# A change to a kernel

A Trainium2 kernel in raw Bass. Each change is traced through the code before it is run; then its result is given, and at the end why.

## The inputs

The reference program's inputs, by name, type and shape:

~~~text
x: float32 [16, 256, 128]
ctx_1024: float32 [16, 64, 128]
L0_xattn_Wq: float32 [128, 128]
L0_xattn_bq: float32 [128]
L0_xattn_Wk: float32 [128, 128]
L0_xattn_bk: float32 [128]
L0_xattn_Wv: float32 [128, 128]
L0_xattn_bv: float32 [128]
L0_xattn_Wo: float32 [128, 128]
L0_xattn_bo: float32 [128]
L0_ffn_Wr: float32 [128, 8]
L0_ffn_br: float32 [8]
L0_ffn_W1: float32 [8, 128, 512]
L0_ffn_b1: float32 [8, 512]
L0_ffn_W2: float32 [8, 512, 128]
L0_ffn_b2: float32 [8, 128]
~~~

## The kernel

This version passes the check below. Parts that the changes do not touch are left out, as marked.

~~~python
import numpy as np
import concourse.bass as bass
from concourse import mybir
from contextlib import ExitStack
F32 = mybir.dt.float32
F32R = mybir.dt.float32r
U32 = mybir.dt.uint32
ALU = mybir.AluOpType
ACT = mybir.ActivationFunctionType
AX_X = mybir.AxisListType.X
P = 128
HEADS = 16
SLOTS = 4
EPS = 1e-5
_WIDTHS = [("ident", P), ("wq_t", P), ("wk_t", P), ("wr", 8), ("bq_col", 1), ("bk_col", 1), ("head_mask", SLOTS),
           ("half_mask", 2), ("max_rows", 2), ("v_fill", 32), ("wv_t", P), ("wo_t", P),
           ("bv_rep", P), ("bo_row", P), ("br_row", 8)]
COL = {}
_at = 0
for _name, _w in _WIDTHS:
    COL[_name] = (_at, _at + _w)
    _at += _w
CONST_W = _at
FIRST_W = COL["wv_t"][0]
def xattn_moe_kernel(nc, x, ctx_t, consts, experts, out):
    B, TOK, D = x.shape
    KEYS = ctx_t.shape[2]
    QT = TOK // P
    HD = D // HEADS
    FC = 4
    F = FC * P
    NE = experts.shape[0]
    HALF = P // 2
    GROUPS = 4
    PAIRS = HEADS // 2
    SCALE = 1.0 / float(np.sqrt(np.float32(HD)))
    assert D == P and QT == 2 and 2 * KEYS == P and HD == 8 and SLOTS == 4 and B == 16
    with ExitStack() as ctx:
        def sb(name, shape, dt=F32):
            return ctx.enter_context(nc.sbuf_tensor(name, shape, dt))
        def psum(name):
            return ctx.enter_context(nc.psum_tensor(name, [P, 2, TOK], F32))
        def sem(name):
            return ctx.enter_context(nc.semaphore(name))
        QB = 3
# ... lines 46 to 48 left out
        minus_half = sb("minus_half", [P, QT])
        minus_one = sb("minus_one", [P, QT])
        eps_sb = sb("eps_sb", [P, QT])
        zeros = sb("zeros", [P, TOK])
        table_in = sb("table_in", [P, QT])
        stats1 = sb("stats1", [P, 2, QT, 6])
        mv1 = sb("mv1", [P, B, QT, 2])
        rstd1 = sb("rstd1", [P, B, QT, 1])
        ve1 = sb("ve1", [P, B, QT, 1])
        nm1 = sb("nm1", [P, B, QT, 1])
        shift1 = sb("shift1", [P, B, QT, 1])
        stats2 = sb("stats2", [P, 2, QT, 6])
        mv2 = sb("mv2", [P, 2, QT, 2])
        rstd2 = sb("rstd2", [P, 2, QT, 1])
        ve2 = sb("ve2", [P, 2, QT, 1])
        xn1 = sb("xn1", [P, B, QT, D])
        xn1_t = sb("xn1_t", [P, TOK])
        q_parts = sb("q_parts", [P, 2, 2, TOK], F32R)
        q_stack = sb("q_stack", [P, QB, SLOTS, TOK], F32R)
        k_parts = sb("k_parts", [P, 2, B * KEYS], F32R)
        k_stack = sb("k_stack", [P, SLOTS, B * KEYS])
        k_all = sb("k_all", [P, SLOTS, B * KEYS], F32R)
        k_diag = sb("k_diag", [P, SLOTS, B, 2, KEYS], F32R)
        v_all = sb("v_all", [P, B, PAIRS, 2 * HD, 2])
        negmax = sb("negmax", [P, 2, QT, HEADS])
        negmax_t = sb("negmax_t", [HEADS, 2, TOK], F32R)
        probs_t = sb("probs_t", [P, PAIRS, TOK])
        heads_sb = sb("heads_sb", [P, 2, TOK])
        numer = sb("numer", [P, 2, TOK])
        denom = sb("denom", [P, 2, TOK])
        inv_sum = sb("inv_sum", [P, TOK])
        attn_t = sb("attn_t", [P, TOK])
        bo_all = sb("bo_all", [P, D])
        x_bo = sb("x_bo", [P, 2, QT, D])
        x1 = sb("x1", [P, 4, QT, D])
        x1_b2 = sb("x1_b2", [P, 2, QT, D])
        xn2 = sb("xn2", [P, 2, QT, D])
        xn2_t = sb("xn2_t", [P, 3, TOK])
        tok_sum = sb("tok_sum", [P, 2])
        route = sb("route", [1, NE])
        route_top = sb("route_top", [1, 8])
        expert_id = sb("expert_id", [1, 2, 8], U32)
        EW = F + FC + F + D
        ew = sb("ew", [P, 3, EW])
        hid_t = sb("hid_t", [P, 2, FC, TOK])
        y_sb = sb("y_sb", [P, 2, QT, D])
        bank_a, bank_b, bank_c, bank_d, bank_e, bank_f, bank_g, bank_q = [psum(f"bank_{k}") for k in "abcdefgq"]
        MAX_BANK = [bank_a, bank_b, bank_c, bank_d]
        SCORE_BANK = [bank_e, bank_f, bank_a, bank_b]
        UP_BANK = [bank_c, bank_d]
        def const(name):
            a, b = COL[name]
            return cst[:, a:b]
        def const_col(name, k):
            a = COL[name][0] + k
            return cst[:, a:a + 1]
        def b1_of(par, c):
            return ew[:, par, F + c:F + c + 1]
        def w2_of(par, c):
            return ew[:, par, F + FC + c * D:F + FC + (c + 1) * D]
        def b2_of(par):
            return ew[:, par, F + FC + F:EW]
        def flat(bank):
            return bank.rearrange("p a t -> p (a t)")
        XLOADS = [0, 1, 2, 4, 10, B]
        PIECE = 4
        CLOADS = [0, 4, 8, B]
        STATS_AT = {-3: (0,), -2: (1,), 0: (2, 3), 1: (4, 5), 2: (6, 7), **{t: (t + 5,) for t in range(3, B - 5)}}
        SCALE_AT = {-3: ((0, 1),), -2: ((1, 2),), 0: ((2, 3),), 1: ((3, 4),), 2: ((4, 6),), 3: ((6, 8),),
                    **{t: ((t + 4, t + 5),) for t in range(4, B - 4)}}
        XN_AT = {1: (3,), 2: (4,), 3: (5,), 4: (6, 7), **{t: (t + 3,) for t in range(5, B - 3)}}
        LATE = 1
        ENDING = 2
        VLATE = 4
        FILLERS = {3: 2}
        RAMP = 5
        def late(n):
            return n < LATE
        def ending(n):
            return n >= ENDING
        ON_DVE = 2
        x_in = [sem(f"x_in{k}") for k in range(len(XLOADS) - 1)]
        cst_in = [sem(f"cst_in{k}") for k in range(2)]
        ctx_in = [sem(f"ctx_in{k}") for k in range(len(CLOADS) - 1)]
        kstack_in = [sem(f"kstack_in{k}") for k in range(3)]
        qstack_in = [sem(f"qstack_in{k}") for k in range(QB)]
        max_in = [sem(f"max_in{k}") for k in range(QB)]
        up_in = [sem(f"up_in{k}") for k in range(3)]
        down_in = [sem(f"down_in{k}") for k in range(3)]
        y_out = [sem(f"y_out{k}") for k in range(2)]
        numer_in = sem("numer_in")
        denom_in = sem("denom_in")
        qzero_done = sem("qzero_done")
        qzero_pool = sem("qzero_pool")
        klo_done = sem("klo_done")
        kall_dve = sem("kall_dve")
        kzero_dve = sem("kzero_dve")
        xn1_dve = sem("xn1_dve")
        bo_done = sem("bo_done")
        st1_raw = sem("st1_raw")
        st1_done = sem("st1_done")
        max_done = sem("max_done")
        qlo_done = sem("qlo_done")
        inv_done = sem("inv_done")
        x1_done = sem("x1_done")
        st2_raw = sem("st2_raw")
        st2_done = sem("st2_done")
        route_done = sem("route_done")
        top_done = sem("top_done")
        id_done = sem("id_done")
        y_done = sem("y_done")
        khi_done = sem("khi_done")
        kall_act = sem("kall_act")
        v_act = sem("v_act")
        xn1_act = sem("xn1_act")
        xn1t_done = sem("xn1t_done")
        qhi_done = sem("qhi_done")
        maxt_done = sem("maxt_done")
        hid_done = sem("hid_done")
        exp_done = sem("exp_done")
        heads_out = sem("heads_out")
        xn2t_done = sem("xn2t_done")
        k_proj = sem("k_proj")
        v_proj = sem("v_proj")
        bv_proj = sem("bv_proj")
        tr1_done = sem("tr1_done")
        q_proj = sem("q_proj")
        smax_done = sem("smax_done")
        tmax_done = sem("tmax_done")
        s_done = sem("s_done")
        pv_done = sem("pv_done")
        o_proj = sem("o_proj")
        tr2_done = sem("tr2_done")
        logit_done = sem("logit_done")
        up_done = sem("up_done")
        down_done = sem("down_done")
        zeros_set = sem("zeros_set")
        half_set = sem("half_set")
        kzero_pool = sem("kzero_pool")
        nm1_done = sem("nm1_done")
        shift1_done = sem("shift1_done")
        kdiag_done = sem("kdiag_done")
        vfill_done = sem("vfill_done")
        ve1_done = sem("ve1_done")
        rstd1_done = sem("rstd1_done")
        ve2_done = sem("ve2_done")
        rstd2_done = sem("rstd2_done")
        xn2_done = sem("xn2_done")
# ... lines 197 to 200 left out
        STEPS = range(-3, B + 6)
        def maxt_bank(n):
            return bank_d if n < RAMP else bank_f
        LAST = B - 1
        def due(t, k):
            return [n for n in range(B) if n + k - (n == LAST and k >= 2) == t]
        def split2(n):
            return max(n + 1 - (B - 2), 0)
        def up_bank(n, half):
            return (bank_a, bank_b)[half] if n == LAST else UP_BANK[half]
        def down_bank(n):
            return bank_e if n == LAST else bank_g
        def live(n):
            return 0 <= n < B
        KGROUPS = [(0, PIECE), (PIECE, 2 * PIECE), (2 * PIECE, B)]
        def k_bank(g):
            return flat(bank_f) if g == 2 else bank_g[:, 1, :]
        def k_cols(g):
            return slice(KGROUPS[g][0] * KEYS, KGROUPS[g][1] * KEYS)
        def v_bank(c):
            return bank_g[:, c // 3, :]
        def cols_of(c):
            return slice(c * PIECE * KEYS, (c + 1) * PIECE * KEYS)
        block = ctx.enter_context(nc.Block())
        @block.sync
        def _(sp):
            def load_x(k):
                a, b = XLOADS[k], XLOADS[k + 1]
                sp.dma_start(x_sb[:, a:b], x[a:b].rearrange("b (p q) d -> p b q d", q=QT)).then_inc(x_in[k], 16)
# ... lines 230 to 233 left out
            def stack_k(g):
                cols = k_cols(g)
                if g == 0:
                    sp.wait_ge(kzero_dve, 1)
                else:
                    sp.wait_ge(kzero_pool, 1)
                sp.wait_ge(khi_done, g + 1)
                for row in range(2):
                    sp.dma_start(k_stack[row::4, :, cols], k_parts[:, 0, cols].bitcast(F32)
                                 ).then_inc(kstack_in[g], 16)
                sp.wait_ge(klo_done, g + 1)
                sp.dma_start(k_stack[2::4, :, cols], k_parts[:, 1, cols].bitcast(F32)).then_inc(kstack_in[g], 16)
            def stack_q_high(n):
                buf = n % QB
                sp.wait_ge(qhi_done, n + 1)
                if n <= 1:
                    sp.wait_ge(qzero_done, n + 1)
                if n == 2:
                    sp.wait_ge(qzero_pool, 1)
                if n >= QB:
                    sp.wait_ge(s_done, GROUPS * (n - QB + 1))
                for row in (0, 2):
                    sp.dma_start(q_stack[row::4, buf].bitcast(F32), q_parts[:, n % 2, 0, :].bitcast(F32)
                                 ).then_inc(qstack_in[buf], 16)
            def stack_q_low(n):
                buf = n % QB
                sp.wait_ge(qlo_done, n + 1)
                sp.dma_start(q_stack[1::4, buf].bitcast(F32), q_parts[:, n % 2, 1, :].bitcast(F32)
                             ).then_inc(qstack_in[buf], 16)
            def stack_max(n):
                buf = n % QB
                sp.wait_ge(maxt_done, n + 1)
                if n >= QB:
                    sp.wait_ge(s_done, GROUPS * (n - QB + 1))
                sp.dma_start(q_stack[3::32, buf].bitcast(F32), negmax_t[:, n % 2, :].bitcast(F32)
                             ).then_inc(max_in[buf], 16)
            def split_heads(n):
                sp.wait_ge(heads_out, n + 1)
                if n >= 2:
                    sp.wait_ge(inv_done, n - 1)
                sp.dma_start(denom[:, n % 2], heads_sb[1::2]).then_inc(denom_in, 16)
                if n >= 2:
                    sp.wait_ge(attn_done, n - 1)
                sp.dma_start(numer[:, n % 2], heads_sb[0::2]).then_inc(numer_in, 16)
            def load_expert(n):
                buf = n % 3
                sp.wait_ge(id_done, n + 1)
                if n >= 3:
                    sp.wait_ge(down_done, n - 2)
                    sp.wait_ge(x1b2_done, n - 2)
                e = sp.value_load(expert_id[0:1, n % 2, 0:1], min_val=0, max_val=NE - 1)
                for a, b, landed in ((0, F + FC, up_in), (F + FC, EW, down_in)):
                    sp.dma_start(ew[:, buf, a:b], experts[bass.ds(e, 1), :, a:b].rearrange("o p c -> p (o c)")
                                 ).then_inc(landed[buf], 16)
            def store_y(n):
                par = n % 2
                sp.wait_ge(y_done, n + 1)
                sp.dma_start(out[n:n + 1].rearrange("b (p q) d -> p (b q d)", q=QT),
                             y_sb[:, par].rearrange("p q d -> p (q d)")).then_inc(y_out[par], 16)
            for t in STEPS:
                for n in due(t, 6):
                    store_y(n)
                if live(t - 2) and t - 2 < LAST:
                    split_heads(t - 2)
                if live(t + 1) and t < RAMP:
                    stack_q_high(t + 1)
                for n in due(t, 4):
# ... lines 301 to 304 left out
                if live(t):
                    stack_max(t)
                if live(t + 1) and t >= RAMP:
                    stack_q_high(t + 1)
                if live(t + 1):
# ... lines 310 to 325 left out
        def _(pool):
# ... lines 327 to 331 left out
            def zero_q():
                nc.gpsimd.memset(q_stack[:, 2].bitcast(F32), 0.0).then_inc(qzero_pool, 1)
            def scale1(a, b):
                group = slice(a, b)
                def like(c):
                    return c[:].unsqueeze(1).unsqueeze(3).to_broadcast([P, b - a, QT, 1])
# ... lines 338 to 350 left out
            def norm2(n):
# ... lines 352 to 359 left out
                if n >= 2:
                    pool.wait_ge(tr2_done, n - 1)
                for q in range(1 if split2(n) else QT):
                    nc.gpsimd.tensor_scalar(xn2[:, par, q, :], x1[:, n % 4, q, :], mv2[:, par, q, 0:1],
                                            rstd2[:, par, q, :], ALU.subtract, ALU.mult).then_inc(xn2_done, 1)
            def diag_k(c, h):
                some = slice(PIECE * c, PIECE * (c + 1))
                pool.wait_ge(kstack_in[min(c, 2)], 16 * 3)
                nc.gpsimd.tensor_scalar(k_diag[:, :, some, h, :],
                                        k_stack[:, :, cols_of(c)].rearrange("p s (b k) -> p s b k", k=KEYS),
                                        const_col("half_mask", h), const_col("max_rows", h), ALU.mult, ALU.add
                                        ).then_inc(kdiag_done, 1)
            def fill_v(c):
                mine = v_all[:, PIECE * c:PIECE * (c + 1)].rearrange("p b c r k -> p (b c) (r k)")
                nc.gpsimd.tensor_copy(mine, const("v_fill").unsqueeze(1).to_broadcast([P, PIECE * PAIRS, 32])
                                      ).then_inc(vfill_done, 1)
            def add_bo(n):
                if n == 0:
                    pool.wait_ge(bo_done, 1)
                if n >= 2:
                    pool.wait_ge(x1_done, n - 1)
                nc.gpsimd.tensor_tensor(x_bo[:, n % 2], x_sb[:, n],
                                        bo_all[:].unsqueeze(1).to_broadcast([P, QT, D]), ALU.add
                                        ).then_inc(xbo_done, 1)
            def normalise_heads(n):
                pool.wait_ge(inv_done, n + 1)
                pool.wait_ge(numer_in, 16 * (n + 1))
                if n >= 1:
                    pool.wait_ge(o_proj, n)
                nc.gpsimd.tensor_tensor(attn_t[:], numer[:, n % 2], inv_sum[:], ALU.mult).then_inc(attn_done, 1)
            def add_b2(n):
                pool.wait_ge(down_in[n % 3], 16 * (n // 3 + 1))
                if n >= 2:
                    pool.wait_ge(y_done, n - 1)
                nc.gpsimd.tensor_tensor(x1_b2[:, n % 2], x1[:, n % 4], b2_of(n % 3).unsqueeze(1).to_broadcast([P, QT, D]),
                                        ALU.add).then_inc(x1b2_done, 1)
            pool.wait_ge(half_set, 3)
            for t in STEPS:
                if t == 0:
                    pool.wait_ge(xn1_dve, 2 * QT)
                    zero_q()
                    fill_v(0)
                    diag_k(0, 0)
                    diag_k(0, 1)
                if t == 1:
                    fill_v(1)
                if t == 2:
                    fill_v(2)
                    fill_v(3)
                if live(t - 3) and t - 3 < LAST:
                    normalise_heads(t - 3)
                for n in due(t, 5):
                    if RAMP < t < LAST + 2:
                        add_b2(n)
                for a, b in SCALE_AT.get(t, ()):
                    scale1(a, b)
                for n in due(t, 2):
                    add_bo(n)
                if live(t - 3) and t - 3 < LAST:
                    norm2(t - 3)
                for n in due(t, 5):
                    if t <= RAMP or t >= LAST + 2:
                        add_b2(n)
                if t == LAST + 2:
                    norm2(LAST)
                if t == 1:
                    diag_k(1, 0)
                    diag_k(1, 1)
                if t in (5, 6, 7, 8):
                    diag_k((t - 1) // 2, (t - 1) % 2)
        @block.scalar
        def _(act):
            act.dma_start(cst[:, 0:FIRST_W], consts[:, 0:FIRST_W]).then_inc(cst_in[0], 16)
            act.dma_start(cst[:, FIRST_W:], consts[:, FIRST_W:]).then_inc(cst_in[1], 16)
            for k in (1, 2):
                some = slice(CLOADS[k], CLOADS[k + 1])
                act.dma_start(ctx_sb[:, some], ctx_t[some].rearrange("b p k -> p b k")).then_inc(ctx_in[k], 16)
            act.wait_ge(half_set, 1)
            nc.scalar.activation(table_in[:], minus_half[:], ACT.Exp)
            def high_k(g):
                act.wait_ge(k_proj, g + 1)
                nc.scalar.activation(k_parts[:, 0, k_cols(g)], k_bank(g), ACT.Identity, bias=const("bk_col")
                                     ).then_inc(khi_done, 1)
            def place_k(c, slots):
                act.wait_ge(khi_done, min(c, 2) + 1)
                for m in slots:
                    nc.scalar.activation(k_all[:, m, cols_of(c)], k_parts[:, 0, cols_of(c)].bitcast(F32), ACT.Copy,
                                         scale=const_col("head_mask", m)).then_inc(kall_act, 1)
            def v_of(c):
                act.wait_ge(v_proj, max(c + 1, 4) if c >= 2 else c + 1)
                act.wait_ge(vfill_done, c + 1)
                for h in range(2):
                    rows = slice(HALF * h, HALF * (h + 1))
                    mine = v_all[rows, PIECE * c:PIECE * (c + 1)].rearrange("p b c r k -> p (b c) r k")
                    nc.scalar.copy(mine[:, :, HD * h:HD * (h + 1), 0],
                                   v_bank(c)[rows].rearrange("p (c d) -> p c d", d=HD)).then_inc(v_act, 1)
            def normalise_x(n):
                act.wait_ge(shift1_done, n + 1 - ON_DVE)
                for q in range(QT):
                    nc.scalar.activation(xn1[:, n, q, :], x_sb[:, n, q, :], ACT.Identity, bias=shift1[:, n, q, :],
                                         scale=rstd1[:, n, q, :]).then_inc(xn1_act, 1)
            def high_q(n):
                par = n % 2
                act.wait_ge(q_proj, n + 1)
                if n >= 2:
                    act.wait_ge(qstack_in[(n - 2) % QB], 48 * ((n - 2) // QB + 1))
                    act.wait_ge(smax_done, n - 1)
                nc.scalar.activation(q_parts[:, par, 0, :], bank_q[:, 1, :], ACT.Identity,
                                     bias=const("bq_col")).then_inc(qhi_done, 1)
            def exp_group(n, g):
                act.wait_ge(s_done, GROUPS * n + g + 1)
                if g == 0 and n >= 1:
                    act.wait_ge(pv_done, n)
                nc.scalar.activation(probs_t[:, 2 * g:2 * g + 2, :], SCORE_BANK[g][:], ACT.Exp,
                                     scale=SCALE).then_inc(exp_done, 1)
            def copy_heads(n):
                act.wait_ge(pv_done, n + 1)
                if n >= 1:
                    act.wait_ge(numer_in, 16 * n)
                    act.wait_ge(denom_in, 16 * n)
                nc.scalar.copy(heads_sb[:], bank_a[:] if n == LAST else bank_g[:]).then_inc(heads_out, 1)
            def xn2_transposed(n):
                par = n % 2
                act.wait_ge(tr2_done, n + 1)
                if n >= 2:
                    act.wait_ge(logit_done, n - 1)
                if n >= 3:
                    act.wait_ge(up_done, 2 * (n - 2))
                nc.scalar.activation(xn2_t[:, n % 3, :], bank_f[:, 0, :], ACT.Identity,
                                     accum_out=tok_sum[:, par:par + 1]).then_inc(xn2t_done, 1)
            def max_transposed(n):
                par = n % 2
                act.wait_ge(tmax_done, n + 1)
                if n >= 2:
                    act.wait_ge(max_in[(n - 2) % QB], 16 * ((n - 2) // QB + 1))
                nc.scalar.copy(negmax_t[:, par, :], maxt_bank(n)[0:HEADS, 0, :]).then_inc(maxt_done, 1)
            def xn1_transposed(n):
                act.wait_ge(tr1_done, n + 1)
                if n >= 1:
                    act.wait_ge(q_proj, n)
                nc.scalar.copy(xn1_t[:], bank_e[:, 0, :]).then_inc(xn1t_done, 1)
            def relu(n, half):
                if half == 0:
                    act.wait_ge(up_in[n % 3], 16 * (n // 3 + 1))
                    if n >= 2:
                        act.wait_ge(down_done, n - 1)
                for c in (2 * half, 2 * half + 1):
                    act.wait_ge(up_done, 2 * n + half + 1)
                    nc.scalar.activation(hid_t[:, n % 2, c, :], up_bank(n, half)[:, c % 2, :], ACT.Relu,
                                         bias=b1_of(n % 3, c)).then_inc(hid_done, 1)
            for t in STEPS:
                if t == -2:
                    high_k(0)
                    place_k(0, (3,))
                if live(t - 4) and not late(t - 4) and not ending(t - 4):
                    xn2_transposed(t - 4)
                if live(t - 2) and t - 2 != LAST:
                    copy_heads(t - 2)
                if live(t + 1) and t < RAMP:
                    xn1_transposed(t + 1)
                    high_q(t + 1)
                if t == 0:
                    high_k(1)
                if live(t - 4) and late(t - 4):
                    xn2_transposed(t - 4)
                if live(t - 1):
                    exp_group(t - 1, 0)
                    exp_group(t - 1, 1)
                if live(t) and t < RAMP:
                    max_transposed(t)
                if live(t - 1):
                    exp_group(t - 1, 2)
                    exp_group(t - 1, 3)
                if t == 0:
                    v_of(0)
                    normalise_x(2)
                    high_k(2)
                    place_k(1, range(SLOTS))
                if t == 1:
                    v_of(1)
                if t == VLATE:
                    v_of(2)
                    v_of(3)
                if live(t + 1) and t >= RAMP:
                    high_q(t + 1)
                if live(t) and t >= RAMP:
                    max_transposed(t)
                for n in due(t, 5):
                    relu(n, 0)
                    if t == LAST + 3:
                        xn2_transposed(LAST)
                    relu(n, 1)
                if t == LAST + 1:
                    copy_heads(LAST)
                for n in XN_AT.get(t, ()):
                    normalise_x(n)
                if live(t + 2) and t >= RAMP - 1:
                    xn1_transposed(t + 2)
                if t in (5, 6):
                    place_k(2, (2 * t - 10, 2 * t - 9))
                if t in (7, 8):
                    place_k(3, (2 * t - 14, 2 * t - 13))
                if live(t - 3) and ending(t - 3) and t - 3 < LAST:
                    xn2_transposed(t - 3)
        @block.tensor
        def _(pe):
            ident = const("ident")
            def keep_busy(bank, times):
                for _ in range(times):
                    nc.tensor.matmul(bank[:, 1, :], zeros[:, 0:P], zeros[:], start=True, stop=True)
            pe.wait_ge(zeros_set, 1)
            keep_busy(bank_f, 4)
            pe.wait_ge(cst_in[0], 16)
            def project_k(g):
                pe.wait_ge(ctx_in[g], 16)
                if g == 1:
                    pe.wait_ge(klo_done, 1)
                if g == 2:
                    pe.wait_ge(bo_done, 1)
                nc.tensor.matmul(k_bank(g), const("wk_t"), ctx_sb[:, KGROUPS[g][0]:KGROUPS[g][1]],
                                 start=True, stop=True).then_inc(k_proj, 1)
            def project_v(c):
                if c == 0:
                    pe.wait_ge(cst_in[1], 16)
                    pe.wait_ge(klo_done, 2)
                if c == 1:
                    pe.wait_ge(klo_done, 2)
                    pe.wait_ge(v_act, 2)
                if c == 2:
                    pe.wait_ge(heads_out, VLATE - 1)
                    pe.wait_ge(x1_done, VLATE - 2)
                for k in range(PIECE):
                    for h in range(2):
                        mm = nc.tensor.matmul(v_bank(c)[HALF * h:HALF * (h + 1), k * HALF:(k + 1) * HALF],
                                              ctx_sb[:, PIECE * c + k, :], const("wv_t")[:, HALF * h:HALF * (h + 1)],
                                              start=True, stop=True, tile_position=(0, HALF * h))
                mm.then_inc(v_proj, 1)
            def project_bv():
                pe.wait_ge(cst_in[1], 16)
                nc.tensor.matmul(bank_f[:, 0, 0:P], const("bv_rep"), const("wo_t"), start=True, stop=True
                                 ).then_inc(bv_proj, 1)
            def scores_for_max(n):
                par = n % 2
                pe.wait_ge(qhi_done, n + 1)
                pe.wait_ge(kall_dve, 1)
                pe.wait_ge(kall_act, 4 * (n // PIECE) + 1)
                if n >= 1:
                    pe.wait_ge(max_done, 4 * n)
                if 1 <= n <= RAMP:
                    pe.wait_ge(maxt_done, n)
                if n >= 2:
                    pe.wait_ge(exp_done, GROUPS * (n - 1))
                if n >= 6:
                    pe.wait_ge(hid_done, 4 * (n - 5))
                for q in range(QT):
                    for tile in range(4):
                        rows = slice(32 * tile, 32 * (tile + 1))
                        mm = nc.tensor.matmul(MAX_BANK[tile][:, q, :], q_parts[rows, par, 0, q * P:(q + 1) * P],
                                              k_all[rows, :, n * KEYS:(n + 1) * KEYS], start=True, stop=True,
                                              tile_position=(32 * tile, 0))
                mm.then_inc(smax_done, 1)
            def heads_product(n):
                if n == LAST:
                    bank = bank_a
                else:
                    bank = bank_g
                if live(n - 4) and n != LAST:
                    pe.wait_ge(y_done, n - 3)
                elif live(n - 2):
                    pe.wait_ge(x1_done, n - 1)
                if 1 <= n < LAST:
                    pe.wait_ge(heads_out, n)
                if n == 0:
                    pe.wait_ge(v_act, 4)
                if n == VLATE - 1:
                    pe.wait_ge(v_act, 8)
                pe.wait_ge(exp_done, GROUPS * (n + 1))
                for c in range(PAIRS):
                    tile, a = c % 4, c // 4
                    mm = nc.tensor.matmul(bank[32 * tile:32 * (tile + 1), a, :],
                                          v_all[:, n, c].rearrange("p r k -> p (r k)"), probs_t[:, c, :],
                                          start=True, stop=True, tile_position=(0, 32 * tile))
                mm.then_inc(pv_done, 1)
            def logits(n):
                par = n % 2
                pe.wait_ge(xn2t_done, n + 1)
                if late(n) and n + 4 < RAMP:
                    pe.wait_ge(qlo_done, n + 6)
                elif live(n + 4):
                    pe.wait_ge(qlo_done, n + 5)
                if n >= 1:
                    pe.wait_ge(route_done, n)
                nc.tensor.matmul(bank_q[0:1, 0, 0:NE], tok_sum[:, par:par + 1], const("wr"),
                                 start=True, stop=True).then_inc(logit_done, 1)
            def scores_t(n):
                buf = n % QB
                pe.wait_ge(qstack_in[buf], 48 * (n // QB + 1))
                pe.wait_ge(max_in[buf], 16 * (n // QB + 1))
                if n < 3 * PIECE:
                    pe.wait_ge(kdiag_done, 2 * (n // PIECE + 1))
                else:
                    pe.wait_ge(kdiag_done, 8)
                if n == 0:
                    pe.wait_ge(klo_done, 3)
                pe.wait_ge(xn1t_done, min(n + 3, B))
                for shalf in range(2):
                    if shalf == 0 and n >= 3:
                        pe.wait_ge(xn2t_done, n - 2)
                    if shalf == 1 and live(n + 1):
                        pe.wait_ge(max_done, 4 * (n + 1) + 2)
                    for low in range(2):
                        for i in range(2):
                            rows = slice(HALF * i, HALF * (i + 1))
                            slot = 2 * shalf + low
                            mm = nc.tensor.matmul(SCORE_BANK[2 * shalf + i][:, low, :],
                                                  k_diag[rows, slot, n].rearrange("p h k -> p (h k)"),
                                                  q_stack[rows, buf, slot, :], start=True, stop=True)
                            if low == 1:
                                mm.then_inc(s_done, 1)
            def project_o(n):
                pe.wait_ge(attn_done, n + 1)
                if n + 1 < LAST:
                    pe.wait_ge(heads_out, n + 2)
                elif n < LAST:
                    pe.wait_ge(y_done, n - 2)
                else:
                    pe.wait_ge(exp_done, GROUPS * B)
                bank = bank_b if n == LAST else bank_g
                for q in range(QT):
                    mm = nc.tensor.matmul(bank[:, 0, q * P:(q + 1) * P], attn_t[:, q * P:(q + 1) * P],
                                          const("wo_t"), start=True, stop=True)
                mm.then_inc(o_proj, 1)
            def project_q(n):
                pe.wait_ge(xn1t_done, n + 1)
                if n >= 1:
                    pe.wait_ge(qlo_done, n)
                if n <= RAMP:
                    if live(n - 6):
                        pe.wait_ge(route_done, n - 5)
                elif live(n - 5):
                    pe.wait_ge(route_done, n - 4)
                nc.tensor.matmul(bank_q[:, 1, :], const("wq_t"), xn1_t[:], start=True, stop=True
                                 ).then_inc(q_proj, 1)
            def transpose_max(n):
                par = n % 2
                pe.wait_ge(max_done, 4 * (n + 1))
                if n >= RAMP:
                    pe.wait_ge(exp_done, GROUPS * (n - 1) + 2)
                for q in range(QT):
                    mm = nc.tensor.transpose(maxt_bank(n)[0:HEADS, 0, q * P:(q + 1) * P], negmax[:, par, q, :], ident)
                mm.then_inc(tmax_done, 1)
            def up(n, half):
                if half == 0:
                    pe.wait_ge(up_in[n % 3], 16 * (n // 3 + 1))
                if live(n + 5):
                    pe.wait_ge(max_done, 4 * (n + 5) + 3 + half)
                elif n == LAST:
                    pe.wait_ge(heads_out, B)
                    pe.wait_ge(x1_done, B)
                else:
                    pe.wait_ge(hid_done, 4 * (n - 1) + 2 * half + 2)
                for c in (2 * half, 2 * half + 1):
                    mm = nc.tensor.matmul(up_bank(n, half)[:, c % 2, :], ew[:, n % 3, c * P:(c + 1) * P],
                                          xn2_t[:, n % 3, :], start=True, stop=True)
                mm.then_inc(up_done, 1)
            def transpose1(n):
                if n < ON_DVE:
                    pe.wait_ge(xn1_dve, QT * (n + 1))
                else:
                    pe.wait_ge(xn1_act, QT * (n + 1 - ON_DVE))
                if live(n - 3):
                    pe.wait_ge(exp_done, GROUPS * (n - 3) + 1)
                if n >= 1:
                    pe.wait_ge(xn1t_done, n)
                for q in range(QT):
                    mm = nc.tensor.transpose(bank_e[:, 0, q * P:(q + 1) * P], xn1[:, n, q, :], ident)
                mm.then_inc(tr1_done, 1)
            def down(n, half):
                if half == 0:
                    pe.wait_ge(down_in[n % 3], 16 * (n // 3 + 1))
                    if live(n + 2) and n + 2 < LAST:
                        pe.wait_ge(x1_done, n + 3)
                    elif n < LAST:
                        pe.wait_ge(x1_done, min(n + 3, LAST))
                        pe.wait_ge(y_done, n)
                pe.wait_ge(hid_done, 4 * n + 2 * half + 2)
                for c in (2 * half, 2 * half + 1):
                    for q in range(QT):
                        mm = nc.tensor.matmul(down_bank(n)[:, 0, q * P:(q + 1) * P],
                                              hid_t[:, n % 2, c, q * P:(q + 1) * P],
                                              w2_of(n % 3, c), start=(c == 0 and q == 0), stop=(c == FC - 1),
                                              skip_group_check=True)
                if half == 1:
                    mm.then_inc(down_done, 1)
            def transpose2(n):
                par = n % 2
                pe.wait_ge(xn2_done, QT * (n + 1) - split2(n))
                if split2(n):
                    pe.wait_ge(xn2_dve, split2(n))
                if live(n + 3) and n + 3 >= RAMP:
                    pe.wait_ge(maxt_done, n + 4)
                elif live(n + 2):
                    pe.wait_ge(exp_done, GROUPS * (n + 2) + 2)
                else:
                    pe.wait_ge(xn2t_done, n)
                for q in range(QT):
                    mm = nc.tensor.transpose(bank_f[:, 0, q * P:(q + 1) * P], xn2[:, par, q, :], ident)
                mm.then_inc(tr2_done, 1)
            for t in STEPS:
                if t == -2:
                    project_k(0)
                    keep_busy(bank_f, 2)
                if live(t):
                    scores_for_max(t)
                if live(t - 4) and not late(t - 4) and not ending(t - 4):
                    transpose2(t - 4)
                if live(t - 2) and t - 2 != LAST:
                    heads_product(t - 2)
                if live(t + 1) and t < RAMP:
                    transpose1(t + 1)
                    project_q(t + 1)
                if t == -1:
                    project_bv()
                if t == 0:
                    project_k(1)
                if t == 3:
                    project_o(0)
                if live(t - 4) and late(t - 4):
                    transpose2(t - 4)
                if live(t - 4) and not late(t - 4) and t - 4 < LAST:
                    logits(t - 4)
                if live(t - 1):
                    scores_t(t - 1)
                if live(t) and t < RAMP:
                    transpose_max(t)
                if t == 0:
                    project_v(0)
                    project_k(2)
                if t == 1:
                    project_v(1)
                if live(t - 3) and 0 < t - 3 < LAST:
                    project_o(t - 3)
                if t == VLATE:
                    project_v(2)
                    project_v(3)
                if t in FILLERS:
                    keep_busy(bank_c, FILLERS[t])
                if live(t - 4) and late(t - 4):
                    logits(t - 4)
                if live(t + 1) and t >= RAMP:
                    project_q(t + 1)
                if live(t) and t >= RAMP:
                    transpose_max(t)
                for n in due(t, 5):
                    up(n, 0)
                    up(n, 1)
                if t == LAST + 2:
                    project_o(LAST)
                if t == LAST + 3:
                    transpose2(LAST)
                    logits(LAST)
                if t == LAST + 1:
                    heads_product(LAST)
                if live(t + 2) and t >= RAMP - 1:
                    transpose1(t + 2)
                for n in due(t, 5):
                    down(n, 0)
                    down(n, 1)
                if live(t - 3) and ending(t - 3) and t - 3 < LAST:
                    transpose2(t - 3)
        @block.vector
        def _(dve):
            nc.vector.memset(k_stack[:, :, 0:4 * KEYS], 0.0).then_inc(kzero_dve, 1)
            nc.vector.memset(q_stack[:, 0].bitcast(F32), 0.0).then_inc(qzero_done, 1)
            def low_k(g):
                dve.wait_ge(khi_done, g + 1)
                nc.vector.scalar_tensor_tensor(
                    out=k_parts[:, 1, k_cols(g)], in0=k_bank(g), scalar=const("bk_col"),
                    in1=k_parts[:, 0, k_cols(g)].bitcast(F32), op0=ALU.add, op1=ALU.subtract).then_inc(klo_done, 1)
            def place_k():
                dve.wait_ge(khi_done, 1)
                for m in range(3):
                    st = nc.vector.tensor_scalar(k_all[:, m, cols_of(0)], k_parts[:, 0, cols_of(0)].bitcast(F32),
                                                 const_col("head_mask", m), None, ALU.mult)
                st.then_inc(kall_dve, 1)
            def add_bias_rows():
                dve.wait_ge(bv_proj, 1)
                nc.vector.tensor_tensor(bo_all[:], bank_f[:, 0, 0:P], const("bo_row"), ALU.add).then_inc(bo_done, 1)
            def normalise_x(n):
                dve.wait_ge(rstd1_done, n + 1)
                for q in range(QT):
                    nc.vector.tensor_scalar(xn1[:, n, q, :], x_sb[:, n, q, :], mv1[:, n, q, 0:1],
                                            rstd1[:, n, q, :], ALU.subtract, ALU.mult).then_inc(xn1_dve, 1)
            def add_y(n):
                par = n % 2
                dve.wait_ge(down_done, n + 1)
                dve.wait_ge(x1b2_done, n + 1)
                if n >= 2:
                    dve.wait_ge(y_out[par], 16 * (n // 2))
                nc.vector.tensor_tensor(y_sb[:, par], down_bank(n)[:, 0, :].rearrange("p (q d) -> p q d", q=QT),
                                        x1_b2[:, par], ALU.add).then_inc(y_done, 1)
            def reduce_max(n, tiles):
                par = n % 2
                if tiles[0] == 0:
                    dve.wait_ge(smax_done, n + 1)
                    if n >= 2:
                        dve.wait_ge(tmax_done, n - 1)
                for tile in tiles:
                    nc.vector.tensor_reduce(negmax[:, par, :, SLOTS * tile:SLOTS * (tile + 1)],
                                            MAX_BANK[tile][:].rearrange("p q (s k) -> p q s k", k=KEYS),
                                            AX_X, ALU.max, negate=True).then_inc(max_done, 1)
            def route_logits(n):
                dve.wait_ge(logit_done, n + 1)
                if n >= 1:
                    dve.wait_ge(id_done, n)
                nc.vector.scalar_tensor_tensor(out=route[:], in0=bank_q[0:1, 0, 0:NE], scalar=1.0 / TOK,
                                               in1=const("br_row")[0:1], op0=ALU.mult, op1=ALU.add
                                               ).then_inc(route_done, 1)
            def route_best(n):
                dve.wait_ge(route_done, n + 1)
                nc.vector.max(route_top[:], route[:]).then_inc(top_done, 1)
                dve.wait_ge(top_done, n + 1)
                if n >= 2:
                    dve.wait_ge(up_in[(n - 2) % 3], 16 * ((n - 2) // 3 + 1))
                nc.vector.max_index(expert_id[:, n % 2, :], route_top[:], route[:]).then_inc(id_done, 1)
            def add_x1(n):
                par = n % 2
                dve.wait_ge(o_proj, n + 1)
                dve.wait_ge(xbo_done, n + 1)
                if n >= 4:
                    dve.wait_ge(x1b2_done, n - 3)
                bank = bank_b if n == LAST else bank_g
                nc.vector.tensor_tensor(x1[:, n % 4], bank[:, 0, :].rearrange("p (q d) -> p q d", q=QT),
                                        x_bo[:, par], ALU.add).then_inc(x1_done, 1)
            def stats2_of(n):
                par = n % 2
                dve.wait_ge(x1_done, n + 1)
                for q in range(QT):
                    st = nc.vector.bn_stats(stats2[:, par, q, :], x1[:, n % 4, q, :])
                st.then_inc(st2_raw, 1)
                dve.wait_ge(st2_raw, n + 1)
                if n >= 2:
                    dve.wait_ge(xn2_done, QT * (n - 1))
                for q in range(QT):
                    st = nc.vector.bn_aggr(mv2[:, par, q, :], stats2[:, par, q, :])
                st.then_inc(st2_done, 1)
            def stats1_of(n):
                par = n % 2
                for k, first in enumerate(XLOADS[:-1]):
                    if n == first:
                        dve.wait_ge(x_in[k], 16)
                for q in range(QT):
                    st = nc.vector.bn_stats(stats1[:, par, q, :], x_sb[:, n, q, :])
                st.then_inc(st1_raw, 1)
                dve.wait_ge(st1_raw, n + 1)
                for q in range(QT):
                    st = nc.vector.bn_aggr(mv1[:, n, q, :], stats1[:, par, q, :])
                st.then_inc(st1_done, 1)
            def low_q(n):
                par = n % 2
                dve.wait_ge(qhi_done, n + 1)
                if n >= 2:
                    dve.wait_ge(qstack_in[(n - 2) % QB], 48 * ((n - 2) // QB + 1))
                nc.vector.scalar_tensor_tensor(
                    out=q_parts[:, par, 1, :], in0=bank_q[:, 1, :], scalar=const("bq_col"),
                    in1=q_parts[:, par, 0, :].bitcast(F32), op0=ALU.add, op1=ALU.subtract
                ).then_inc(qlo_done, 1)
            def invert_sums(n):
                dve.wait_ge(denom_in, 16 * (n + 1))
                if n >= 1:
                    dve.wait_ge(attn_done, n)
                nc.vector.reciprocal(inv_sum[:], denom[:, n % 2]).then_inc(inv_done, 1)
            def normalise_heads(n):
                dve.wait_ge(inv_done, n + 1)
                dve.wait_ge(numer_in, 16 * (n + 1))
                dve.wait_ge(o_proj, n)
                nc.vector.tensor_tensor(attn_t[:], numer[:, n % 2], inv_sum[:], ALU.mult).then_inc(attn_done, 1)
            def norm2_second(n):
                par = n % 2
                dve.wait_ge(rstd2_done, n + 1)
                dve.wait_ge(tr2_done, n - 1)
                nc.vector.tensor_scalar(xn2[:, par, 1, :], x1[:, n % 4, 1, :], mv2[:, par, 1, 0:1],
                                        rstd2[:, par, 1, :], ALU.subtract, ALU.mult).then_inc(xn2_dve, 1)
            for t in STEPS:
# ... lines 944 to 962 left out
                if t == LAST + 3:
                    route_logits(LAST)
                    route_best(LAST)
                if live(t + 1) and 0 <= t < RAMP:
                    low_q(t + 1)
                if t == 0:
# ... lines 969 to 980 left out
                if live(t - 4) and late(t - 4):
                    route_logits(t - 4)
                    route_best(t - 4)
                if live(t + 1) and t >= RAMP:
                    low_q(t + 1)
                for n in STATS_AT.get(t, ()):
# ... lines 987 to 993 left out
_ARGS = ["x", "ctx_t", "consts", "experts"]
def kernel(**inputs):
# ... lines 996 to 999 left out
    B, TOK, D = x.shape
    KEYS = ctx.shape[1]
    W1, W2 = a["L0_ffn_W1"], a["L0_ffn_W2"]
    NE, _, F = W1.shape
    HD = D // HEADS
# ... lines 1005 to 1039 left out
    for name in _ARGS:
        v = np.ascontiguousarray(arrays[name])
        in_map[f"in_{name}"] = v
        args.append(nc.dram_tensor(f"in_{name}", v.shape, mybir.dt.from_np(v.dtype), kind="ExternalInput").ap())
    args.append(nc.dram_tensor("out_y", x.shape, F32, kind="ExternalOutput").ap())
# ... lines 1045 to 1048 left out
~~~

## The check

Each version is built for the chip and then run in the instruction-level simulator with its race detector on. The run must end, and the outputs must be finite and agree with the reference within bounds. A version can fail by a data race, a semaphore race, a deadlock, NaN or inf, wrong values, a read of memory that it has not written, or a refusal by the build. The simulator fills memory that was never written with NaN and refuses most reads of bytes that still belong to an earlier tile. The race detector takes semaphore waits and drains, with what follows from them, as order. Queue order serves between TensorE's matmuls and transposes, except in the row-tile case below; on another engine it does not order a compute instruction's write after an earlier compute instruction's read, whatever the distance. It also counts as data races, when nothing orders them, two engines on one PSUM bank and 32-partition quadrant, reads included; two matmuls from different row tiles of one tiling mode into one bank and quadrant; and two Pool instructions in which different Q7 cores both read or both write the same 16 partitions, the cores being counted from each operand's start partition. A wait on an engine's compute instruction covers its earlier compute instructions. Most reads of SBUF or PSUM bytes last written under another tensor's name are refused, padding included.

## Change 1, to the kernel above

~~~diff
--- before.py
+++ after.py
@@ -119,8 +119,8 @@
         XN_AT = {1: (3,), 2: (4,), 3: (5,), 4: (6, 7), **{t: (t + 3,) for t in range(5, B - 3)}}
         LATE = 1
         ENDING = 2
-        VLATE = 4
-        FILLERS = {3: 2}
+        V_AT = {1: 1, 2: 2, 3: 3}
+        FILLERS = {1: 2, 2: 1, 3: 1, 4: 2}
         RAMP = 5
         def late(n):
             return n < LATE
@@ -446,7 +446,7 @@
                     nc.scalar.activation(k_all[:, m, cols_of(c)], k_parts[:, 0, cols_of(c)].bitcast(F32), ACT.Copy,
                                          scale=const_col("head_mask", m)).then_inc(kall_act, 1)
             def v_of(c):
-                act.wait_ge(v_proj, max(c + 1, 4) if c >= 2 else c + 1)
+                act.wait_ge(v_proj, c + 1)
                 act.wait_ge(vfill_done, c + 1)
                 for h in range(2):
                     rows = slice(HALF * h, HALF * (h + 1))
@@ -535,11 +535,8 @@
                     normalise_x(2)
                     high_k(2)
                     place_k(1, range(SLOTS))
-                if t == 1:
-                    v_of(1)
-                if t == VLATE:
-                    v_of(2)
-                    v_of(3)
+                if t in V_AT:
+                    v_of(V_AT[t])
                 if live(t + 1) and t >= RAMP:
                     high_q(t + 1)
                 if live(t) and t >= RAMP:
@@ -585,9 +582,8 @@
                 if c == 1:
                     pe.wait_ge(klo_done, 2)
                     pe.wait_ge(v_act, 2)
-                if c == 2:
-                    pe.wait_ge(heads_out, VLATE - 1)
-                    pe.wait_ge(x1_done, VLATE - 2)
+                if c >= 2:
+                    pe.wait_ge(heads_out, c - 1)
                 for k in range(PIECE):
                     for h in range(2):
                         mm = nc.tensor.matmul(v_bank(c)[HALF * h:HALF * (h + 1), k * HALF:(k + 1) * HALF],
@@ -631,8 +627,8 @@
                     pe.wait_ge(heads_out, n)
                 if n == 0:
                     pe.wait_ge(v_act, 4)
-                if n == VLATE - 1:
-                    pe.wait_ge(v_act, 8)
+                if n in (1, 2):
+                    pe.wait_ge(v_act, 4 + 2 * n)
                 pe.wait_ge(exp_done, GROUPS * (n + 1))
                 for c in range(PAIRS):
                     tile, a = c % 4, c // 4
@@ -775,8 +771,12 @@
                     transpose2(t - 4)
                 if live(t - 2) and t - 2 != LAST:
                     heads_product(t - 2)
+                if t == 0:
+                    keep_busy(bank_e, 1)
                 if live(t + 1) and t < RAMP:
                     transpose1(t + 1)
+                    if 1 <= t < RAMP - 1:
+                        keep_busy(bank_e, 1)
                     project_q(t + 1)
                 if t == -1:
                     project_bv()
@@ -790,18 +790,17 @@
                     logits(t - 4)
                 if live(t - 1):
                     scores_t(t - 1)
+                if t == 0:
+                    keep_busy(bank_e, 2)
                 if live(t) and t < RAMP:
                     transpose_max(t)
                 if t == 0:
                     project_v(0)
                     project_k(2)
-                if t == 1:
-                    project_v(1)
+                if t in V_AT:
+                    project_v(V_AT[t])
                 if live(t - 3) and 0 < t - 3 < LAST:
                     project_o(t - 3)
-                if t == VLATE:
-                    project_v(2)
-                    project_v(3)
                 if t in FILLERS:
                     keep_busy(bank_c, FILLERS[t])
                 if live(t - 4) and late(t - 4):
~~~

### Trace

1. The diff, hunk by hunk.
   - `VLATE` goes. `V_AT = {1: 1, 2: 2, 3: 3}` and a larger `FILLERS` come in.
   - ACT `v_of(c)` now waits `v_proj` at `c + 1`.
   - The ACT loop runs `v_of(1)`, `v_of(2)`, `v_of(3)` at t = 1, 2, 3.
   - `project_v(c)` for c >= 2 waits `heads_out >= c - 1`. The `x1_done` wait is dropped.
   - `heads_product(n)` for n = 1, 2 waits `v_act >= 4 + 2 * n`.
   - PE gains `keep_busy(bank_e, 1)` at t = 0, and the same call at t = 1, 2, 3 between `transpose1(t + 1)` and `project_q(t + 1)`.
   - PE gains `keep_busy(bank_e, 2)` at t = 0 after the `scores_t` slot.
   - `project_v` follows `V_AT`, before the filler on bank_c.

2. Geometry. Each `psum` tensor is [128, 2, 256] fp32, so 2 * 256 * 4 = 2048 bytes, one whole bank. Index 0 and index 1 of its middle dimension are two halves of one bank in all four quadrants. By the Trainium skill's PSUM page, two engines in one bank and quadrant collide even at disjoint columns.

3. V counts. `v_of(0)` at t = 0 gives `v_act` 2, `v_of(1)` gives 4, `v_of(2)` at t = 2 gives 6, `v_of(3)` at t = 3 gives 8. `heads_product(0)` runs at t = 2 and waits 4. `heads_product(1)` at t = 3 waits 6, and `heads_product(2)` at t = 4 waits 8. V chunk 1 is first needed at n = 4 and chunk 3 at n = 12, so the data is early enough.

4. Can these waits form a cycle? At t = 2, PE `project_v(2)` waits `heads_out >= 1`, which comes from `copy_heads(0)`. That copy stands earlier in ACT's t = 2 step than `v_of(2)` and needs only `pv_done` 1, already issued by PE. At t = 3, `project_v(3)` waits `heads_out >= 2` from `copy_heads(1)`, again ahead of `v_of(3)`. `vfill_done` 3 and 4 come from Pool at t = 2. `ctx_in[2]` was waited for by `project_k(2)` at t = 0. No printed line makes a cycle here.

5. Is bank_g free for `project_v(2)`? `heads_product(0)` waited `v_act >= 4`, so the V copies of chunks 0 and 1 have finished. `heads_out >= 1` puts `copy_heads(0)` before the write. No `project_o` has run at t = 2, so no `add_x1` read is due. `heads_product(1)` then waits `v_act >= 6`, after `v_of(2)` has read. Closed.

6. Is bank_g free for `project_v(3)` at t = 3? It writes `bank_g[:, 1, :]`. In the same step `project_o(0)` wrote `bank_g[:, 0]`, and DVE `add_x1(0)` reads that half after `o_proj` 1. PE's waits between are those of `scores_t(2)` (up to `max_done >= 14`, `xn1t_done >= 5`) and of `transpose_max(3)` (`max_done >= 16`). None names `x1_done`. Whether `max_done` 16 covers `add_x1(0)` depends on DVE's order in lines 944 to 962 and 969 to 980, which are left out. At t = 4 the printed order requires `add_x1(1)` after `reduce_max(4)`, because `project_o(1)` follows `transpose_max(4)`. A like order at t = 3 would leave the read open, but this stays unproved.

7. `keep_busy(bank_e, 1)` at t = 0, ahead of `transpose1(1)`. The possible other party is ACT's `nc.scalar.copy(xn1_t[:], bank_e[:, 0, :])` for n = 0. `project_q(0)` at t = -1 had PE wait `xn1t_done >= 1`, so that read is over. `zeros` was waited for through `zeros_set`. Closed.

8. `keep_busy(bank_e, 2)` at t = 0, after `project_q(1)`. That call waited `xn1t_done >= 2`, and `xn1_transposed(1)` is the latest reader of bank_e. No exp has been issued on it. Closed by `pe.wait_ge(xn1t_done, n + 1)`.

9. `keep_busy(bank_e, 1)` at t = 1, 2, 3. At t = 1 PE runs `transpose1(2)`, whose second transpose carries `mm.then_inc(tr1_done, 1)` and brings it to 3. The next PE instruction is the added matmul, writing `bank_e[:, 1, :]` over all 128 partitions. Only after it comes `project_q(2)` with `pe.wait_ge(xn1t_done, 3)`.
   - ACT in `xn1_transposed(2)` runs `act.wait_ge(tr1_done, 3)` and then reads `bank_e[:, 0, :]`.
   - Does anything hold the matmul until this read ends? The waits ahead of it in `transpose1(2)` are `xn1_act >= 2` and `xn1t_done >= 2`, both older than the read.
   - Does anything hold the read until the matmul ends? The increment sits on the transpose, before the matmul, so `tr1_done` 3 says nothing about it. ACT's second wait, `q_proj >= 2`, was met by `project_q(1)` at t = 0.
   - So a TensorE write and a ScalarE read on bank_e, quadrants 0 to 3, are unordered both ways. Queue order helps only within PE.

10. Other trips of the same line. At t = 2 the pair is `tr1_done` 4 with `q_proj` 2 -> 3, and at t = 3 it is `tr1_done` 5 with `q_proj` 4. The shape repeats: the matmul lies between the increment and the wait for the reader. At t = 4 the test `1 <= t < RAMP - 1` is false, so the last exposed trip is t = 3.

11. Step 10's t = 2 count needs correcting: `xn1_transposed(3)` waits `q_proj >= 3`, met by `project_q(2)` at t = 1. It still precedes the added matmul, so the finding stands.

12. Does the filler harm values? It writes zeros to half 1 of bank_e with `start=True`. The scores of n = t - 2 were consumed before `transpose1(t + 1)`, through `exp_done >= GROUPS * (n - 3) + 1`; at t = 2 that is `exp_done >= 1`. At t = 1 no scores exist yet. `scores_t` rewrites the bank later with `start=True`. The clearing touches bits only, so half 0 keeps its data.

13. Fillers on bank_c at t = 1 to 4. They follow `transpose_max(t)`, which waits `max_done >= 4 * (t + 1)`, so DVE's tile 2 reduction of that bank is complete. The next scores overwrite the zeros. Closed.

14. Weighing. The fault at step 9 is present on every schedule at t = 1, 2 and 3, since no semaphore relates the two accesses. The bank_g question at step 6 is only possible and comes later. No cycle or wrong count was found. The forecast is that the race detector reports a PSUM bank conflict on bank_e between the added matmul and ACT's copy in `xn1_transposed(2)`.

Verdict before the run: it fails with a data race (chance of passing: 3 in 100).

### Result

The version failed with a data race.

~~~text
PsumBankConflict: PSUM bank conflict (core 0): Activation READ(bank_e) and the earlier PE WRITE(bank_e) both use PSUM bank 4, partitions 0-31, and nothing orders them: the earlier instruction is PE instruction #48 and engine Activation is only synchronized with PE instructions through #47.
Prior Instruction I-1809 :  PE Matmult out=[dt.float32@bank_e_set+256:[[512, 128], [1, 256]]] in=[dt.float32@zeros_set:[[256, 128], [1, 256]], dt.float32@zeros_set:[[256, 128], [1, 128]]] start_tensor_calc=True stop_tensor_calc=True tile_size=(128, 128) tile_position=(0, 0) 
Current Instruction I-1108 : ACT TensorCopy wait:S[q_proj]>=2 out=[dt.float32@xn1_t_set:[[256, 128], [1, 256]]] in=[dt.float32@bank_e_set:[[512, 128], [1, 256]]]  update:S[xn1t_done]++1
~~~

## Trying a fix

Step 9 found it: PE #48 is the t = 1 filler, #47 the transpose before it; ACT waiting `q_proj` 2 reads bank_e. The filler must precede `transpose1`. Step 6's dropped `x1_done` wait likely leaves bank_g open at t = 3, so chunk 3 regains it.

~~~diff
--- before.py
+++ after.py
@@ -585,4 +585,6 @@
                 if c >= 2:
                     pe.wait_ge(heads_out, c - 1)
+                if c == 3:
+                    pe.wait_ge(x1_done, 1)
                 for k in range(PIECE):
                     for h in range(2):
@@ -775,7 +777,7 @@
                     keep_busy(bank_e, 1)
                 if live(t + 1) and t < RAMP:
-                    transpose1(t + 1)
                     if 1 <= t < RAMP - 1:
                         keep_busy(bank_e, 1)
+                    transpose1(t + 1)
                     project_q(t + 1)
                 if t == -1:
~~~

The moved filler follows the `xn1t_done` wait of the previous `project_q` and, from t = 2, the `exp_done` wait of `scores_for_max`; `tr1_done` now covers it for ACT. The new wait orders `add_x1(0)` before `project_v(3)` and `v_of(3)`. A deadlock would need `add_x1(0)` to stand late in the left-out DVE loop, which is unlikely because `heads_product(2)` needs the same count at t = 4. Chance of passing: 90 in 100.

The patched version passed the check.

The run confirms that the patched version passes; it was not run on a chip. Moving the filler cures the bank_e fault and gives up its overlap with ACT's copy. "The filler must precede `transpose1`" is too strong: after `project_q(t + 1)`, whose `xn1t_done` wait covers the copy, would also do. The need for the `x1_done` wait was guessed from left-out vector lines, and no run tested that hunk alone.

## Why change 1 failed

The deciding rule is in the Trainium skill's PSUM page: two engines need ordering per bank and quadrant, even at disjoint columns. Before the change, no PE write stood between `transpose1(t + 1)` and the `xn1t_done` wait of `project_q(t + 1)`, so ACT's copy was over before PE went on.

On a chip, harm is possible. The PSUM page reports a collision error for overlapping TensorE writes and ScalarE reads, with readers mostly getting wrong data, so the transposed activations could be corrupted.

The trace in hindsight. The forecast before the first run was right, and step 9 decided it. Step 11 rightly replaced the t = 2 count in step 10: `xn1_transposed(3)` waits `q_proj >= 3`.

Step 6 rested on left-out vector lines: whether `add_x1(0)` could still read `bank_g` when `project_v(3)` writes it. The results do not settle that for the failing version, since its run stopped earlier. The patched version does not have the doubt, because `pe.wait_ge(x1_done, 1)` for c == 3 puts that read before the write, and so also before ACT's read of the same bank in `v_of(3)`.

To carry over. When a TensorE write is inserted between the increment that releases another engine's read of a PSUM bank and the wait for that read, check whether it touches the same bank and quadrant, even at other columns. If it does, semaphores must order the write and the read, in either direction.
